# A change to a kernel

A Trainium2 kernel in raw Bass. Each change is traced through the code before it is run; then its result is given, and at the end why.

## The inputs

The reference program's inputs, by name, type and shape:

~~~text
x: float32 [8, 512, 512]
ctx_1024: float32 [8, 512, 512]
g_xattn: float32 [2]
g_ffn: float32 [2]
L0_xattn_W_Q: float32 [512, 512]
L0_xattn_b_Q: float32 [512]
L0_xattn_W_K: float32 [512, 512]
L0_xattn_b_K: float32 [512]
L0_xattn_W_V: float32 [512, 512]
L0_xattn_b_V: float32 [512]
L0_xattn_W_O: float32 [512, 512]
L0_xattn_b_O: float32 [512]
L0_ffn_w_gate: float32 [2048, 512]
L0_ffn_w_up: float32 [2048, 512]
L0_ffn_w_down: float32 [512, 2048]
L1_ffn_weight: float32 [512, 512]
L1_ffn_bias: float32 [512]
L1_ffn_delta_w: float32 [512, 16]
L1_ffn_delta_act: float32 [1]
~~~

## The kernel

This version passes the check below. Parts that the changes do not touch are left out, as marked.

~~~python
import concourse.bass as bass
import concourse.mybir as mybir
from contextlib import ExitStack
F32, F32R, BF16 = mybir.dt.float32, mybir.dt.float32r, mybir.dt.bfloat16
ALU = mybir.AluOpType
ACT = mybir.ActivationFunctionType
AX = mybir.AxisListType
P = 128
EPS = 1e-5
ROUND = 12582912.0
class Clock:
    def __init__(self, period, batches):
        self.period, self.batches, self.steps = period, batches, []
    def add(self, time, rank, name, *args):
        self.steps.append((time, rank, name, args))
    def order(self, late={}):
        placed = []
        for n, (time, rank, name, args) in enumerate(self.steps):
            time += late.get(name, 0)
            placed.append((time % self.period, rank, n, -(time // self.period), name, args))
        return [(shift, name, args) for _, _, _, shift, name, args in sorted(placed)]
    def run(self, engine, window, late={}):
        order = self.order(late)
        shifts = [shift for shift, _, _ in order]
        def emit(it):
            for shift, name, args in order:
                if not isinstance(it, int) or 0 <= it + shift < self.batches:
                    window(it, shift, name, args)
        lo, hi = max(1, -min(shifts)), self.batches - max(shifts)
        if hi - lo < 2:
            hi = lo
        for it in range(-max(shifts), lo):
            emit(it)
        if hi > lo:
            with engine.Fori(lo, hi) as it:
                emit(it)
        for it in range(hi, self.batches - min(shifts)):
            emit(it)
PASSED = {}
def wait_count(engine, sem, it, shift, per_batch, count, unit=1):
    offset = (shift * per_batch + count) * unit
    value = it * (per_batch * unit) + offset
    if isinstance(it, int):
        if value <= 0:
            return
    else:
        assert (1 + shift) * per_batch + count > 0
    window, reached = PASSED.get((id(engine), id(sem)), (None, 0))
    if window is it and reached >= offset:
        return
    PASSED[id(engine), id(sem)] = (it, offset)
    engine.wait_ge(sem, value)
def sync_wait(sp, held, *args):
    wait_count(sp, *args)
    sp.sem_inc(held, 1)
def clear_semaphores(nc):
    used = sorted(nc.released_uncleared_semaphores)
    first, last = used[0], used[-1]
    assert len(set(used)) == last - first + 1
    with nc.Block() as block:
        @block.sync
        def _(sp):
            sp.sem_clear(range(first, last + 1))
class Turns:
    def __init__(self, banks, users, batches, read_out):
        self.banks, self.users, self.batches, self.read_out = banks, users, batches, read_out
        self.turn = {key: n for n, (_, key) in enumerate(users)}
        assert len(users) % len(banks) == 0
    def bank(self, *key):
        return self.banks[self.turn[key] % len(self.banks)]
    def wait_free(self, engine, it, *key):
        n, back = self.turn[key] - len(self.banks), 0
        while back <= 3:
            while n < 0:
                n, back = n + len(self.users), back + 1
            shift, who = self.users[n]
            if not isinstance(it, int) or 0 <= it - back + shift < self.batches:
# ... lines 78 to 84 stand in the diff
    SCALE = float(DH) ** -0.5
    HI, LO = 0, 1
    Q, K = 0, 1
    STAGE = 4
    PASSES = [(HI, HI), (LO, HI), (HI, LO)]
    with ExitStack() as ctx:
        def sb(name, shape, dt):
            return ctx.enter_context(nc.sbuf_tensor("a_" + name, shape, dt))
        def pb(name):
            return ctx.enter_context(nc.psum_tensor("a_" + name, [P, 512], F32))
        def sem(name):
            return ctx.enter_context(nc.semaphore("a_" + name))
        w = {n: sb("w_" + n, [P, C, 2, D], F32R) for n in "qkv"}
        bias = sb("bias", [P, 3, G], F32)
        xt = sb("xt", [P, C, 2, S], F32R)
        ct = sb("ct", [P, C, 2, S], F32R)
        stage = sb("stage", [P, STAGE, D], F32)
        part = sb("part", [P, 2, 2, S], F32R)
        stack = sb("stack", [P, G, 2, J, S], F32R)
        v = sb("v", [P, T, D], F32)
# ... lines 105 to 120 stand in the diff
        mx = [pb("mx0"), pb("mx1")]
# ... lines 122 to 130 stand in the diff
        mt_full, mt_done = sem("mt_full"), sem("mt_done")
        mx_full, mx_done = sem("mx_full"), sem("mx_done")
        s_full, exp_done = sem("s_full"), sem("exp_done")
        pv_full, pv_copied, acc_done = sem("pv_full"), sem("pv_copied"), sem("acc_done")
# ... lines 135 to 142 stand in the diff
            @block.sync
            def _(sp):
                for n, (name, src) in enumerate((("q", w_q), ("k", w_k), ("v", w_v))):
                    sp.dma_start(probs[:, n], src.rearrange("(c p) e -> p c e", p=P)).then_inc(w_loaded, 16)
# ... lines 147 to 157 stand in the diff
                for n, name in enumerate("qkv"):
                    nc.scalar.activation(w[name][:, :, HI, :], probs[:, n], ACT.Copy).then_inc(w_hi, 1)
            @block.vector
            def _(dve):
# ... lines 162 to 168 stand in the diff
                                            ALU.subtract).then_inc(w_lo, 1)
                dve.wait_ge(w_lo, 3)
            @block.gpsimd
# ... lines 172 to 220 stand in the diff
            if kind == "t":
                wait_count(pe, t_hi, it, shift, 2 * T, n + 1)
                wait_count(pe, t_lo, it, shift, 2 * T, n + 1)
# ... lines 224 to 237 stand in the diff
                def window(it, shift, name, args):
                    b = it + shift
                    if name == "load":
                        i, = args
                        sync_wait(sp, held, t_full, it, shift, 2 * T, i - STAGE + 1)
# ... lines 243 to 267 stand in the diff
                        sync_wait(sp, held, biased, it, shift, G, g + 1)
                        sp.dma_start(attn_t[bass.ds(b, 1), g], attn[:, g % 2, :]).then_inc(stored[g % 2], 16)
                ck.run(sp, window)
                for s in stored:
                    sp.wait_ge(s, NB * G // 2 * 16)
            @block.tensor
            def _(pe):
                def window(it, shift, name, args):
                    if name == "t":
                        i, = args
                        if i < T:
                            wait_count(pe, ln_done, it, shift, T, i + 1)
                        else:
                            stage_wait(pe, it, shift, i)
                        turns.wait_free(pe, it, "t", i)
                        for c in range(C):
                            last = nc.tensor.transpose(turns.bank("t", i)[:, c * P:(c + 1) * P],
                                                       stage[:, i % STAGE, c * P:(c + 1) * P], ident[:])
                        last.then_inc(t_full, 1)
                    elif name == "qk":
                        g, side, c = args
                        if c == 0:
                            n = T if side == Q else 2 * T
                            wait_count(pe, t_hi, it, shift, 2 * T, n)
                            wait_count(pe, t_lo, it, shift, 2 * T, n)
                            turns.wait_free(pe, it, "qk", g, side)
                        src = xt if side == Q else ct
                        for n, (a, m) in enumerate(PASSES):
                            last = nc.tensor.matmul(turns.bank("qk", g, side)[:], w["qk"[side]][:, c, a, g * P:(g + 1) * P],
                                                    src[:, c, m, :], start=c == 0 and n == 0, stop=c == C - 1 and n == 2)
# ... lines 298 to 332 stand in the diff
                        wait_count(pe, exp_done, it, shift, G * T * J, g * T * J + (k + 1) * J)
                        if k == 0:
                            wait_count(pe, pv_copied, it, shift, G, g)
                        if g == 0:
                            wait_count(pe, v_done, it, shift, T, k + 1)
                        for j in range(J):
                            h = g * J + j
                            last = nc.tensor.matmul(pvb[DH * j:DH * (j + 1), :], v[:, k, h * DH:(h + 1) * DH], probs[:, k, j, :],
                                                    start=k == 0, stop=k == T - 1)
                        last.then_inc(pv_full, 1)
                    elif name == "den":
# ... lines 344 to 349 stand in the diff
                ck.run(pe, window)
            @block.scalar
            def _(act):
                def window(it, shift, name, args):
                    if name == "t":
                        i, = args
                        dst = xt if i < T else ct
                        if i == 0:
                            wait_count(act, qk_full, it, shift, 2 * G, -1)
                        if i == T:
                            wait_count(act, qk_full, it, shift, 2 * G, 0)
                            wait_count(act, v_full, it, shift, T, 0)
                        wait_count(act, t_full, it, shift, 2 * T, i + 1)
                        nc.scalar.activation(dst[:, :, HI, (i % T) * P:(i % T + 1) * P],
                                             turns.bank("t", i)[:].rearrange("p (c s) -> p c s", c=C), ACT.Copy).then_inc(t_hi, 1)
# ... lines 365 to 384 stand in the diff
                        wait_count(act, s_full, it, shift, G * T * J, g * T * J + i + 1)
                        if j == 0:
                            wait_count(act, pv_full, it, shift, G * T, (g - 1) * T + k + 1)
                            wait_count(act, acc_done, it, shift, G * (T - 1), (g - 1) * (T - 1) + max(k, 1))
                        nc.scalar.activation(probs[:, k, j, :], sc[i % 2][:], ACT.Exp, scale=SCALE).then_inc(exp_done, 1)
                    elif name == "pvcopy":
                        g, = args
                        wait_count(act, pv_full, it, shift, G * T, (g + 1) * T)
                        wait_count(act, attn_done, it, shift, G, g)
                        nc.scalar.activation(pv[:], pvb[:], ACT.Copy).then_inc(pv_copied, 1)
                    elif name == "bias":
                        g, = args
# ... lines 397 to 403 stand in the diff
                    if name == "ln1":
                        i, = args
                        stage_wait(dve, it, shift, i)
                        wait_count(dve, ln_mv, it, shift, T, i - T + 1)
                        nc.vector.bn_stats(stats[:, i, :], stage[:, i, :]).then_inc(ln_stats, 1)
                        wait_count(dve, ln_stats, it, shift, T, i + 1)
                        wait_count(dve, ln_done, it, shift, T, i - T + 1)
# ... lines 411 to 421 stand in the diff
                        wait_count(dve, t_hi, it, shift, 2 * T, i + 1)
                        at = slice((i % T) * P, (i % T + 1) * P)
                        nc.vector.tensor_tensor(dst[:, :, LO, at], turns.bank("t", i)[:].rearrange("p (c s) -> p c s", c=C),
                                                dst[:, :, HI, at].bitcast(F32), ALU.subtract).then_inc(t_lo, 1)
                    elif name == "qk" and args[2] == C - 1:
                        g, side, _ = args
                        wait_count(dve, qk_hi, it, shift, 2 * G, 2 * g + side + 1)
                        nc.vector.scalar_tensor_tensor(part[:, side, LO, :], turns.bank("qk", g, side)[:], bias[:, side, g:g + 1],
                                                       part[:, side, HI, :].bitcast(F32), ALU.add, ALU.subtract).then_inc(qk_lo, 1)
                    elif name == "max":
                        g, i = args
                        j, t = i // T, i % T
# ... lines 434 to 452 stand in the diff
                def window(it, shift, name, args):
                    if name == "ln1":
                        i, = args
                        wait_count(pool, ln_mv, it, shift, T, i + 1)
                        wait_count(pool, ln_rstd, it, shift, T, i - T + 1)
                        nc.gpsimd.tensor_tensor(veps[:, i:i + 1], mv[:, i, 1:2], eps[:], ALU.add).then_inc(ln_eps, 1)
                        wait_count(pool, ln_eps, it, shift, T, i + 1)
                        wait_count(pool, ln_done, it, shift, T, i - T + 1)
                        nc.gpsimd.tensor_tensor(rstd[:, i:i + 1], veps[:, i:i + 1], mhalf[:], ALU.pow).then_inc(ln_rstd, 1)
                    elif name == "acc":
                        g, k = args
                        wait_count(pool, exp_done, it, shift, G * T * J, g * T * J + (k + 1) * J)
                        if k == 1:
                            wait_count(pool, den_full, it, shift, G, g)
                        else:
# ... lines 468 to 473 stand in the diff
    D, O = w_o.shape[0], weight.shape[0]
    C, R = D // P, N // P
    BL = 32
    NBL = D // BL
    HI, LO = 0, 1
    EXP_BITS = 0x7F800000
# ... lines 480 to 482 left out
    W = R * 512 // CH
    RING = banks[4:7]
# ... lines 485 to 492 left out
    ident = k1("ident", [P, P])
# ... lines 494 to 503 left out
    def spread(ap):
        return ap.unsqueeze(2).broadcast_to([P, NBL, BL])
    with ExitStack() as sub:
        def tb(name, shape, dt=F32):
            return sub.enter_context(nc.sbuf_tensor("p_" + name, shape, dt))
        def sem(name):
            return sub.enter_context(nc.semaphore("p_" + name))
# ... lines 511 to 525 left out
        raw_loaded = [[sem(f"raw{n}_{c}") for c in range(CH)] for n in range(3)]
        linked, gated, tanh_done, exp_done, ident_done = (sem(n) for n in ("linked", "gated", "tanh", "exp", "ident"))
# ... lines 528 to 530 left out
        with nc.Block() as block:
            @block.sync
            def _(sp):
# ... lines 534 to 549 left out
            def _(pool):
                nc.gpsimd.memset(ident[:], 0.0).then_inc(ident_done, 1)
                pool.wait_ge(ident_done, 1)
                nc.gpsimd.affine_select(out=ident[:], in_=ident[:], compare_op=ALU.not_equal, fill=1.0, base=0,
                                        pattern=[[-1, P]], channel_multiplier=1).then_inc(ident_done, 1)
                pool.wait_ge(ident_done, 2)
            @block.scalar
            def _(act):
# ... lines 558 to 563 left out
                def keep(n, o):
                    u = n * R + o
                    act.wait_ge(turned, u + 1)
                    bank = RING[u % len(RING)][:].rearrange("p (c s) -> p c s", c=4)
# ... lines 568 to 596 left out
            def _(dve):
# ... lines 598 to 654 left out
            def _(pe):
# ... lines 656 to 676 left out
    return dict(wo=wo, wgu=wgu, wd=wd, bo=bo, coef=coef), dict(w1=w1, bf=bf, cact=cact, gates=gates, ident=ident, eps=eps, mhalf=mhalf, minus=minus)
def ffn_phase(nc, NB, banks, weights, x, attn_t, x_out):
    S, D = x.shape[1], x.shape[2]
    wo, wgu, wd, bo, coef, gates, ident, eps, mhalf = (weights[n] for n in ("wo", "wgu", "wd", "bo", "coef", "gates", "ident",
                                                                           "eps", "mhalf"))
    N = wgu.shape[3]
    T, C, M = S // P, D // P, N // 512
    R = N // P
    HI, LO = 0, 1
    PASSES = [(HI, HI), (LO, HI), (HI, LO)]
    X4 = 4
    QMAX = 127.0
    with ExitStack() as ctx:
        def sb(name, shape, dt):
            return ctx.enter_context(nc.sbuf_tensor("b_" + name, shape, dt))
        def sem(name):
            return ctx.enter_context(nc.semaphore("b_" + name))
        held = sem("held")
# ... lines 695 to 706 left out
        mv = sb("mv", [P, 2], F32)
        veps = sb("veps", [P, 1], F32)
        rstd = sb("rstd", [P, 1], F32)
        nbias = sb("nbias", [P, 1], F32)
# ... lines 711 to 717 left out
        stored = [sem(f"stored{i}") for i in range(2)]
        a_hi, a_lo, x_pre = sem("a_hi"), sem("a_lo"), sem("x_pre")
        o_full, x1_done = sem("o_full"), sem("x1_done")
        ln_stats, ln_mv, ln_eps, ln_rstd, ln_done = (sem(n) for n in ("ln_stats", "ln_mv", "ln_eps", "ln_rstd", "ln_done"))
        scaled, ln_bias = sem("scaled"), sem("ln_bias")
# ... lines 723 to 726 left out
        W = 100
        at = dict(load=-300, split=-255, o=-190, ln1=-168, norm=-138, quant=-100, xturn=-55, gu=0, gu_step=22,
                  hquant=92, hturn=115, hturn_step=22, down=203, store=230, x1=20, tanh=-3, hid=20, act_quant=12,
                  act_hquant=8, dve_turn=4, act_turn=4, x2=25, pool_split=12, pool_ln=10)
        ck = Clock(W * T, NB)
        for t in range(T):
            base = W * t
# ... lines 734 to 740 left out
        def read_out(pe, it, shift, who):
# ... lines 742 to 745 left out
        turns = Turns(banks[4:6], [(shift, (name, *args)) for shift, name, args in ck.order()
                                   if name in ("xturn", "hturn")], NB, read_out)
        with nc.Block() as block:
            @block.sync
            def _(sp):
                def window(it, shift, name, args):
# ... lines 752 to 767 left out
            def _(pe):
                def window(it, shift, name, args):
# ... lines 770 to 815 left out
            def _(act):
                def window(it, shift, name, args):
# ... lines 818 to 822 left out
                    elif name == "norm":
# ... lines 824 to 826 left out
                        nc.scalar.activation(xn[:, t % 2, :], x1[:, t % X4, :], ACT.Identity, scale=rstd[:],
                                             bias=nbias[:]).then_inc(ln_done, 1)
                    elif name == "quant":
                        wait_count(act, scaled, it, shift, T, t + 1)
                        nc.scalar.activation(xn[:, t % 2, :], xn[:, t % 2, :], ACT.Copy, scale=tok[:, t % X4, 3:4],
                                             bias=ROUND).then_inc(xq_ready, 1)
# ... lines 833 to 845 left out
                    elif name == "hquant":
                        wait_count(act, h_step, it, shift, T * 5, t * 5 + 4)
                        wait_count(act, hmax_done, it, shift, T * M, (t + 1) * M)
                        nc.scalar.activation(hid[:, t % 2, :], hid[:, t % 2, :], ACT.Copy, scale=htok[:, t % 2, 3:4],
                                             bias=ROUND).then_inc(hq_ready, 1)
# ... lines 851 to 860 left out
            def _(dve):
                def window(it, shift, name, args):
# ... lines 863 to 916 left out
                    elif name == "hquant":
                        k = htok[:, t % 2]
                        def step(n):
# ... lines 920 to 947 left out
            def _(pool):
                def window(it, shift, name, args):
# ... lines 950 to 965 left out
def final_phase(nc, NB, banks, weights, x, ctx_in, x_out):
    S, D = x.shape[1], x.shape[2]
    w1, bf, cact, gates, ident, eps, mhalf, minus = (weights[n] for n in ("w1", "bf", "cact", "gates", "ident", "eps",
                                                                          "mhalf", "minus"))
    T, C = S // P, D // P
    PAIR = 2
# ... lines 972 to 974 left out
    HI, LO = 0, 1
    PASSES = [(HI, HI), (LO, HI), (HI, LO)]
# ... lines 977 to 979 left out
    with ExitStack() as ctx:
        def sb(name, shape, dt):
            return ctx.enter_context(nc.sbuf_tensor("c_" + name, shape, dt))
        def sem(name):
            return ctx.enter_context(nc.semaphore("c_" + name))
        held = sem("held")
# ... lines 986 to 991 left out
        ct = sb("ct", [P, PAIR, C, 2, S], F32R)
# ... lines 993 to 996 left out
        probs = sb("probs", [P, R2, S], F32)
# ... lines 998 to 1005 left out
        mv = sb("mv", [P, 2, 2], F32)
        veps = sb("veps", [P, 2], F32)
        rstd = sb("rstd", [P, 2], F32)
        nmean = sb("nmean", [P, 2], F32)
        nbias = sb("nbias", [P, 2], F32)
# ... lines 1011 to 1013 left out
        stored = [sem(f"stored{i}") for i in range(R2)]
# ... lines 1015 to 1019 left out
        pv_full, row_recip, row_scaled, x3_done, x3_pre = sem("pv_full"), sem("row_recip"), sem("row_scaled"), sem("x3_done"), sem("x3_pre")
        unit_ready, scaled_y, quant_step = sem("unit_ready"), sem("scaled_y"), sem("quant_step")
        ln_nmean = [sem("ln1_nmean"), sem("ln2_nmean")]
        ln_bias = [sem("ln1_bias"), sem("ln2_bias")]
        scale_step, scaled, rounded, y_done = (sem(n) for n in ("scale_step", "scaled", "rounded", "y_done"))
        y_turned, yt_done, f_full, out_done = sem("y_turned"), sem("yt_done"), sem("f_full"), sem("out_done")
        W = 100
        at = dict(cload=-440, cload_step=99, cturn=-354, cturn_step=100, xload=-190, ln=-95, norm=-58, xturn=-44,
                  score=0, recip=40, pturn=42, pv=62, ln2=104, norm2=118, scale=139, scale_step=4, quant=165,
                  quant_step=11, yturn=251, ffn=337, store=351, max=26, exp=33, x3=26, out=18, act_turn=17,
                  dve_turn=12, pool_scale=6, pool_quant=8, pool_ln=0)
        ck = Clock(W * TT, NB // PAIR)
        for t in range(TT):
            base = W * t
            h, k = t // T, t % T
            first = W * T * h
# ... lines 1036 to 1047 left out
        def read_out(pe, it, shift, who):
            kind, t = who
            for s in {"cturn": (c_hi, c_lo), "xturn": (x_hi, x_lo), "pturn": (p_hi, p_lo), "yturn": (yt_done,)}[kind]:
                wait_count(pe, s, it, shift, TT, t + 1)
        turns = Turns(banks[0:4], [(shift, (name, *args)) for shift, name, args in ck.order()
                                   if name in ("cturn", "xturn", "pturn", "yturn")], NB // PAIR, read_out)
        with nc.Block() as block:
            @block.sync
            def _(sp):
                def window(it, shift, name, args):
# ... lines 1058 to 1075 left out
            def _(pe):
# ... lines 1077 to 1081 left out
                def window(it, shift, name, args):
# ... lines 1083 to 1130 left out
            def _(act):
                def split(name, it, t):
                    return turns.bank(name, t)[:].rearrange("p (c s) -> p c s", c=C)
                def window(it, shift, name, args):
# ... lines 1135 to 1143 left out
                    elif name == "norm":
# ... lines 1145 to 1148 left out
                        nc.scalar.activation((xn, y)[n][:, t % R2, :], xr[:, t % XR, :], ACT.Identity, scale=rstd[:, n:n + 1],
                                             bias=nbias[:, n:n + 1]).then_inc(ln[n][4], 1)
# ... lines 1151 to 1170 left out
            def _(dve):
# ... lines 1172 to 1174 left out
                def window(it, shift, name, args):
# ... lines 1176 to 1240 left out
                    elif name == "recip":
                        wait_count(dve, exp_done, it, shift, TT, t + 1)
                        wait_count(dve, row_scaled, it, shift, TT, t - 1)
                        nc.vector.reciprocal(row[:, t % R2, 2:3], row[:, t % R2, 1:2]).then_inc(row_recip, 1)
                    elif name == "pv":
                        wait_count(dve, row_scaled, it, shift, TT, t + 1)
                        wait_count(dve, pv_full, it, shift, TT, t + 1)
                        wait_count(dve, ln[0][4], it, shift, TT, t + 1)
                        nc.vector.scalar_tensor_tensor(xr[:, t % XR, :], bank_pv[:], row[:, t % R2, 3:4], xr[:, t % XR, :],
                                                       ALU.mult, ALU.add).then_inc(x3_done, 1)
                    elif name == "ffn":
                        wait_count(dve, f_full, it, shift, TT, t + 1)
                        wait_count(dve, x3_pre, it, shift, TT, t + 1)
                        wait_count(dve, stored[t % R2], it, shift, TT // R2, t // R2, 16)
                        nc.vector.scalar_tensor_tensor(xo[:, t % R2, :], bank_f[:], cact[:, 3:4], xr[:, t % XR, :],
                                                       ALU.mult, ALU.add).then_inc(out_done, 1)
                ck.run(dve, window, dict(score=at["max"], pv=at["x3"], ffn=at["out"], xturn=at["dve_turn"], pturn=at["dve_turn"], cturn=at["dve_turn"]))
            @block.gpsimd
            def _(pool):
                def window(it, shift, name, args):
                    t = args[0]
                    h, k = t // T, t % T
                    if name == "cturn":
                        wait_count(pool, cn_hi, it, shift, TT, t + 1)
                        nc.gpsimd.tensor_tensor(cn[:, h, k, LO, :], craw[:, t % R2, :], cn[:, h, k, HI, :].bitcast(F32),
                                                ALU.subtract).then_inc(cn_lo, 1)
                    elif name == "ln":
# ... lines 1268 to 1271 left out
                        wait_count(pool, ln_bias[n], it, shift, TT, t)
                        nc.gpsimd.tensor_tensor(veps[:, n:n + 1], mv[:, n, 1:2], eps[:], ALU.add).then_inc(s_eps, 1)
                        wait_count(pool, s_eps, it, shift, TT, t + 1)
                        wait_count(pool, s_done, it, shift, TT, t)
                        nc.gpsimd.tensor_tensor(rstd[:, n:n + 1], veps[:, n:n + 1], mhalf[:], ALU.pow).then_inc(s_rstd, 1)
                        nc.gpsimd.tensor_tensor(nmean[:, n:n + 1], mv[:, n, 0:1], minus[:], ALU.mult).then_inc(ln_nmean[n], 1)
                        wait_count(pool, s_rstd, it, shift, TT, t + 1)
                        wait_count(pool, ln_nmean[n], it, shift, TT, t + 1)
                        nc.gpsimd.tensor_tensor(nbias[:, n:n + 1], nmean[:, n:n + 1], rstd[:, n:n + 1], ALU.mult).then_inc(ln_bias[n], 1)
                    elif name == "recip":
                        wait_count(pool, row_recip, it, shift, TT, t + 1)
                        wait_count(pool, x3_done, it, shift, TT, t - 1)
                        nc.gpsimd.tensor_tensor(row[:, t % R2, 3:4], row[:, t % R2, 2:3], gates[:, 0, 1:2], ALU.mult).then_inc(row_scaled, 1)
                    elif name == "scale" and args[1] == 3:
                        wait_count(pool, scaled, it, shift, TT, t + 1)
                        wait_count(pool, scaled_y, it, shift, TT, t - 1)
                        nc.gpsimd.tensor_tensor(blk[:, t % R2, 3], blk[:, t % R2, 2], cact[:, 2:3].broadcast_to([P, NBL]),
                                                ALU.mult).then_inc(unit_ready, 1)
                        wait_count(pool, unit_ready, it, shift, TT, t + 1)
                        nc.gpsimd.tensor_tensor(blocks(y[:, t % R2, :]), blocks(y[:, t % R2, :]), spread(blk[:, t % R2, 3]),
                                                ALU.mult).then_inc(scaled_y, 1)
                        nc.gpsimd.tensor_tensor(xr[:, t % XR, :], xr[:, t % XR, :], bf[:], ALU.add).then_inc(x3_pre, 1)
                    elif name == "quant" and args[1] == 4:
                        wait_count(pool, rounded, it, shift, TT, t + 1)
                        wait_count(pool, scale_step, it, shift, TT * 3, 3 * t + 3)
                        nc.gpsimd.tensor_tensor(blocks(y[:, t % R2, :]), blocks(y[:, t % R2, :]), spread(blk[:, t % R2, 1]),
                                                ALU.mult).then_inc(y_done, 1)
                ck.run(pool, window, dict(scale=at["pool_scale"], quant=at["pool_quant"], ln=at["pool_ln"], cturn=at["dve_turn"]))
# ... lines 1300 to 1309 stand in the diff
        with ExitStack() as keep0:
            layer0, layer1 = prepare_weights(nc, banks, keep0, keep1, w_gate.shape[0], w_o, b_o, w_gate, w_up, w_down, w1, bias1,
                                             delta_w, delta_act, g_xattn, g_ffn)
            ffn_phase(nc, NB, banks, {**layer0, **layer1}, x, attn_t, x_mid)
        final_phase(nc, NB, banks, layer1, x_mid, ctx_in, out)
_INS = ["x", "ctx_1024", "g_xattn", "g_ffn", "L0_xattn_W_Q", "L0_xattn_b_Q", "L0_xattn_W_K", "L0_xattn_b_K",
        "L0_xattn_W_V", "L0_xattn_b_V", "L0_xattn_W_O", "L0_xattn_b_O", "L0_ffn_w_gate", "L0_ffn_w_up",
        "L0_ffn_w_down", "L1_ffn_weight", "L1_ffn_bias", "L1_ffn_delta_w", "L1_ffn_delta_act"]
_OUTS = [((8, 512, 512), "float32")]
def kernel(**inputs):
# ... lines 1320 to 1324 left out
    arrays, args = {}, []
    for name in _INS:
        a = _np.ascontiguousarray(inputs[name])
        arrays[f"in_{name}_dram"] = a
        args.append(nc.dram_tensor(f"in_{name}_dram", a.shape, _mybir.dt.from_np(a.dtype), kind="ExternalInput").ap())
    for i, (shape, dtype) in enumerate(_OUTS):
        dt = _mybir.dt.from_np(_np.dtype(dtype))
        args.append(nc.dram_tensor(f"out_{i}_dram", shape, dt, kind="ExternalOutput").ap())
# ... lines 1333 to 1336 left out
~~~

## The check

Each version is built for the chip and then run in the instruction-level simulator with its race detector on. The run must end, and the outputs must be finite and agree with the reference within bounds. A version can fail by a data race, a semaphore race, a deadlock, NaN or inf, wrong values, a read of memory that it has not written, or a refusal by the build. The simulator fills memory that was never written with NaN and refuses most reads of bytes that still belong to an earlier tile.

## Change 1, to the kernel above

~~~diff
--- before.py
+++ after.py
@@ -78,7 +78,7 @@
                 self.read_out(engine, it, shift - back, who)
                 return
             n -= len(self.banks)
-def attention_phase(nc, NB, x, ctx_in, w_q, b_q, w_k, b_k, w_v, b_v, spill, attn_t):
+def attention_phase(nc, NB, x, ctx_in, w_q, b_q, w_k, b_k, w_v, b_v, attn_t):
     S, D = x.shape[1], x.shape[2]
     DH = 32
     T, C, G, J = S // P, D // P, D // P, P // DH
@@ -105,16 +105,16 @@
         probs = sb("probs", [P, T, J, S], F32)
         acc = sb("acc", [P, J, S], F32)
         pv = sb("pv", [P, S], F32)
-        recip = sb("recip", [P, S], F32)
         attn = sb("attn", [P, 2, S], F32)
-        mrow = sb("mrow", [J, 2, S], F32R)
-        negmax = sb("negmax", [P, 2, T, J], F32)
+        mrow = sb("mrow", [J * T, 2, P], F32R)
+        negmax = sb("negmax", [P, 2, J, T], F32)
         ident = sb("ident", [P, P], F32)
         ones = sb("ones", [P, DH], F32)
         stats = sb("stats", [P, T, 6], F32)
         mv = sb("mv", [P, T, 2], F32)
         veps = sb("veps", [P, T], F32)
         rstd = sb("rstd", [P, T], F32)
+        nbias = sb("nbias", [P, T], F32)
         mhalf = sb("mhalf", [P, 1], F32)
         eps = sb("eps", [P, 1], F32)
         work = [pb("work0"), pb("work1")]
@@ -122,9 +122,10 @@
         sc = [pb("sc0"), pb("sc1")]
         pvb, den = pb("pvb"), pb("den")
         w_loaded, w_hi, w_lo = sem("w_loaded"), sem("w_hi"), sem("w_lo")
-        consts, consts2, rows_ready, rows_copied = sem("consts"), sem("consts2"), sem("rows_ready"), sem("rows_copied")
+        consts, consts2 = sem("consts"), sem("consts2")
         loaded = [sem(f"loaded{i}") for i in range(STAGE)]
-        ln_stats, ln_mv, ln_eps, ln_rstd, ln_done = (sem(n) for n in ("ln_stats", "ln_mv", "ln_eps", "ln_rstd", "ln_done"))
+        ln_stats, ln_mv, ln_eps, ln_rstd, ln_bias, ln_done = (sem(n) for n in ("ln_stats", "ln_mv", "ln_eps", "ln_rstd", "ln_bias",
+                                                                                "ln_done"))
         t_full, t_hi, t_lo = sem("t_full"), sem("t_hi"), sem("t_lo")
         qk_full, qk_hi, qk_lo = sem("qk_full"), sem("qk_hi"), sem("qk_lo")
         v_full, v_done = sem("v_full"), sem("v_done")
@@ -135,8 +136,8 @@
         den_full, recip_done, attn_done = sem("den_full"), sem("recip_done"), sem("attn_done")
         biased = sem("biased")
         held = sem("held")
-        spilled = [sem("spilled_q"), sem("spilled_k")]
-        stacked = [sem("stacked0"), sem("stacked1")]
+        stacked = [[sem(f"stacked{i}_{n}") for n in "qk"] for i in range(2)]
+        FILL = 3 * J * 16
         mrow_put = [sem("mrow0"), sem("mrow1")]
         stored = [sem("stored0"), sem("stored1")]
         with nc.Block() as block:
@@ -147,11 +148,7 @@
                 with nc.allow_non_contiguous_dma(reason="three bias vectors, once"):
                     for n, src in enumerate((b_q, b_k, b_v)):
                         sp.dma_start(bias[:, n, :], src.rearrange("(g p) -> p g", p=P)).then_inc(consts, 16)
-                sp.wait_ge(rows_ready, 1)
-                for g in range(G):
-                    sp.dma_start(stack[96:P, g, K].bitcast(F32), probs[96:P, 3]).then_inc(rows_copied, 16)
                 sp.wait_ge(consts, 48)
-                sp.wait_ge(rows_copied, 16 * G)
             @block.scalar
             def _(act):
                 act.wait_ge(w_loaded, 48)
@@ -162,7 +159,6 @@
                 nc.vector.memset(ones[:], 1.0)
                 nc.vector.memset(mhalf[:], -0.5)
                 nc.vector.memset(eps[:], EPS)
-                nc.vector.memset(stack[96:P, :, Q].bitcast(F32), 0.0)
                 for n, name in enumerate("qkv"):
                     dve.wait_ge(w_hi, n + 1)
                     nc.vector.tensor_tensor(w[name][:, :, LO, :], probs[:, n], w[name][:, :, HI, :].bitcast(F32),
@@ -172,49 +168,46 @@
             def _(pool):
                 nc.gpsimd.memset(ident[:], 0.0).then_inc(consts2, 1)
                 pool.wait_ge(consts2, 1)
-                nc.gpsimd.memset(probs[96:P, 3], 0.0).then_inc(consts2, 1)
-                pool.wait_ge(consts2, 2)
                 nc.gpsimd.affine_select(out=ident[:], in_=ident[:], compare_op=ALU.not_equal, fill=1.0, base=0,
                                         pattern=[[-1, P]], channel_multiplier=1).then_inc(consts2, 1)
+                pool.wait_ge(consts2, 2)
+                nc.gpsimd.memset(stack[96:97, :, K].bitcast(F32), 1.0).then_inc(consts2, 1)
                 pool.wait_ge(consts2, 3)
-                nc.gpsimd.affine_select(out=probs[96:P, 3], in_=probs[96:P, 3], compare_op=ALU.not_equal, fill=1.0,
-                                        base=0, pattern=[[1, J], [0, S]], channel_multiplier=-1).then_inc(rows_ready, 1)
-                pool.wait_ge(rows_ready, 1)
-        at = dict(load=-580, ln1=-544, ln2=-455, tx=-393, tx_step=7, tload=-20, tc=-340, tc_step=3, v=80, v_step=6,
-                  qk=-310, qk_step=6, spill=-8, fill=59, max=-165, mt=4, mrow=-5, score=60, pv=50, acc=52,
-                  pvcopy=180, den=231, recip=240, recip_step=10, norm=275, bias=285, store=290, dve_max=5, act_exp=5,
-                  act_turn=-1, dve_turn=6, act_qk=5, dve_qk=15, act_v=-1, pool_ln=42)
+        at = dict(load=-700, ln1=-660, norm=-615, ln_step=22, tx=-448, tc=-392, t_step=14, tload=5, v=-68, v_tile=42, v_step=10,
+                  max=-165, mt=20, mrow=10, score=60, pv=50, acc=52, pvcopy=182, den=231, recip=240, recip_step=10,
+                  normal=275, bias=300, store=306, dve_max=5, act_exp=5, act_norm=3, act_turn=4, dve_turn=10, act_qk=9, dve_qk=15,
+                  fill=22, act_v=9, act_mt=5, pool_ln=8)
+        qk_at = [[(-336, 13), (-284, 13)], [(-232, 10), (-192, 10)], [(-152, 10), (-112, 10)], [(102, 11), (146, 11)]]
         U = 10
         ck = Clock(G * T * J * U, NB)
         for i in range(T):
-            ck.add(at["load"] + i * U, 0, "load", i)
-            ck.add(at["ln1"] + i * U, 8, "ln1", i)
-            ck.add(at["ln2"] + i * U, 8, "ln2", i)
-            ck.add(at["tx"] + i * at["tx_step"], 1, "t", i)
-            ck.add(at["tx"] + i * at["tx_step"] + at["tload"], 9, "load", T + i)
-            ck.add(at["tc"] + i * at["tc_step"], 1, "t", T + i)
-            ck.add(at["v"] + i * at["v_step"], 2, "v", i)
+            ck.add(at["load"] + i * at["ln_step"], 9, "load", i)
+            ck.add(at["ln1"] + i * at["ln_step"], 8, "ln1", i)
+            ck.add(at["norm"] + i * at["ln_step"], 8, "norm", i)
+            ck.add(at["tx"] + i * at["t_step"], 1, "t", i)
+            ck.add(at["tx"] + i * at["t_step"] + at["tload"], 9, "load", T + i)
+            ck.add(at["tc"] + i * at["t_step"], 1, "t", T + i)
+            for c in range(C):
+                ck.add(at["v"] + i * at["v_tile"] + c * at["v_step"], 2, "v", i, c)
         for g in range(G):
             base = g * T * J * U
             for side in (Q, K):
-                first = base + at["qk"] + side * C * at["qk_step"]
+                first, step = qk_at[g][side]
                 for c in range(C):
-                    ck.add(first + c * at["qk_step"], 3, "qk", g, side, c)
-                last = first + (C - 1) * at["qk_step"] + at["dve_qk"]
-                ck.add(last + at["spill"], 9, "spill", g, side)
-                ck.add(last + at["fill"], 9, "fill", g, side)
+                    ck.add(first + c * step, 3, "qk", g, side, c)
+                ck.add(first + (C - 1) * step + at["fill"], 9, "fill", g, side)
             for i in range(T * J):
                 ck.add(base + at["max"] + i * U, 4, "max", g, i)
                 ck.add(base + at["score"] + i * U, 5, "score", g, i)
             ck.add(base + at["mt"], 0, "mt", g)
-            ck.add(base + at["mrow"], 9, "mrow", g)
+            ck.add(base + at["mt"] + at["mrow"], 9, "mrow", g)
             for k in range(T):
                 ck.add(base + at["score"] + J * k * U + at["pv"], 6, "pv", g, k)
                 if k:
                     ck.add(base + at["score"] + J * k * U + at["acc"], 7, "acc", g, k)
             for q in range(T):
                 ck.add(base + at["score"] + at["recip"] + q * at["recip_step"], 7, "recip", g, q)
-            for rank, name in ((7, "pvcopy"), (7, "den"), (8, "norm"), (8, "bias"), (9, "store")):
+            for rank, name in ((7, "pvcopy"), (7, "den"), (8, "normal"), (8, "bias"), (9, "store")):
                 ck.add(base + at["score"] + at[name], rank, name, g)
         def read_out(pe, it, shift, who):
             kind, n = who[0], who[1]
@@ -224,14 +217,19 @@
             elif kind == "qk":
                 wait_count(pe, qk_hi, it, shift, 2 * G, 2 * n + who[2] + 1)
                 wait_count(pe, qk_lo, it, shift, 2 * G, 2 * n + who[2] + 1)
-            elif kind == "v":
+            else:
                 wait_count(pe, v_done, it, shift, T, n + 1)
-            else:
-                wait_count(pe, mt_done, it, shift, G, n + 1)
-        turns = Turns(work, [(shift, (name, *args[:2])) for shift, name, args in ck.order()
-                             if name in ("t", "v", "mt") or (name == "qk" and args[2] == 0)], NB, read_out)
+        users = []
+        for shift, name, args in ck.order():
+            if name == "t":
+                users.append((shift, ("t", args[0])))
+            elif name in ("qk", "v") and args[-1] == 0:
+                users.append((shift, (name, *args[:-1])))
+        turns = Turns(work, users, NB, read_out)
         def stage_wait(engine, it, shift, i):
             wait_count(engine, loaded[i % STAGE], it, shift, 2 * T // STAGE, i // STAGE + 1, 16)
+        def fill_wait(engine, it, shift, g, side):
+            wait_count(engine, stacked[g % 2][side], it, shift, G // 2, g // 2 + 1, FILL)
         with nc.Block() as block:
             @block.sync
             def _(sp):
@@ -243,25 +241,18 @@
                         src = x if i < T else ctx_in
                         sp.dma_start(stage[:, i % STAGE, :], src[bass.ds(b, 1), (i % T) * P:(i % T + 1) * P, :])\
                             .then_inc(loaded[i % STAGE], 16)
-                    elif name == "spill":
+                    elif name == "fill":
                         g, side = args
                         sync_wait(sp, held, qk_lo, it, shift, 2 * G, 2 * g + side + 1)
-                        sync_wait(sp, held, stacked[g % 2], it, shift, G // 2, g // 2, 96)
-                        sp.dma_start(spill[g % 2, side].rearrange("h p s -> p h s"), part[:, side].bitcast(F32))\
-                            .then_inc(spilled[side], 16)
-                    elif name == "fill":
-                        g, side = args
-                        sync_wait(sp, held, spilled[side], it, shift, G, g + 1, 16)
                         sync_wait(sp, held, s_full, it, shift, G * T * J, (g - G + 1) * T * J)
                         for n, h in enumerate((HI, LO, HI) if side == Q else (HI, HI, LO)):
-                            sp.dma_start(stack[DH * n:DH * (n + 1), g, side].bitcast(F32),
-                                         spill[g % 2, side, h].rearrange("(j r) s -> r j s", j=J))\
-                                .then_inc(stacked[g % 2], 16)
+                            for j in range(J):
+                                sp.dma_start(stack[DH * n:DH * (n + 1), g, side, j, :].bitcast(F32),
+                                             part[DH * j:DH * (j + 1), side, h, :].bitcast(F32)).then_inc(stacked[g % 2][side], 16)
                     elif name == "mrow":
                         g, = args
                         sync_wait(sp, held, mt_done, it, shift, G, g + 1)
-                        sp.dma_start(stack[96:96 + J, g, Q].bitcast(F32),
-                                     mrow[:, g % 2, :].bitcast(F32).unsqueeze(1).broadcast_to([J, J, S]))\
+                        sp.dma_start(stack[96:97, g, Q].bitcast(F32), mrow[:, g % 2, :].bitcast(F32))\
                             .then_inc(mrow_put[g % 2], 16)
                     elif name == "store":
                         g, = args
@@ -298,35 +289,38 @@
                         if c == C - 1:
                             last.then_inc(qk_full, 1)
                     elif name == "v":
-                        i, = args
-                        turns.wait_free(pe, it, "v", i)
-                        for c in range(C):
-                            for n, (a, m) in enumerate(PASSES):
-                                last = nc.tensor.matmul(turns.bank("v", i)[:], ct[:, c, a, i * P:(i + 1) * P], w["v"][:, c, m, :],
-                                                        start=c == 0 and n == 0, stop=c == C - 1 and n == 2)
-                        last.then_inc(v_full, 1)
+                        i, c = args
+                        if c == 0:
+                            wait_count(pe, t_hi, it, shift, 2 * T, T + i + 1)
+                            wait_count(pe, t_lo, it, shift, 2 * T, T + i + 1)
+                            turns.wait_free(pe, it, "v", i)
+                        for n, (a, m) in enumerate(PASSES):
+                            last = nc.tensor.matmul(turns.bank("v", i)[:], ct[:, c, a, i * P:(i + 1) * P], w["v"][:, c, m, :],
+                                                    start=c == 0 and n == 0, stop=c == C - 1 and n == 2)
+                        if c == C - 1:
+                            last.then_inc(v_full, 1)
                     elif name == "max":
                         g, i = args
                         j, t = i // T, i % T
                         if i == 0:
-                            wait_count(pe, stacked[g % 2], it, shift, G // 2, g // 2 + 1, 96)
+                            fill_wait(pe, it, shift, g, Q)
+                            fill_wait(pe, it, shift, g, K)
                         wait_count(pe, mx_done, it, shift, G * T * J, g * T * J + i - 1)
                         nc.tensor.matmul(mx[i % 2][:], stack[0:96, g, Q, j, t * P:(t + 1) * P], stack[0:96, g, K, j, :],
                                          start=True, stop=True).then_inc(mx_full, 1)
                     elif name == "mt":
                         g, = args
                         wait_count(pe, mx_done, it, shift, G * T * J, (g + 1) * T * J)
-                        turns.wait_free(pe, it, "mt", g)
-                        for t in range(T):
-                            last = nc.tensor.transpose(turns.bank("mt", g)[0:J, t * P:(t + 1) * P], negmax[:, g % 2, t, :], ident[:])
-                        last.then_inc(mt_full, 1)
+                        wait_count(pe, recip_done, it, shift, G * T, (g - 1) * T)
+                        nc.tensor.transpose(den[0:J * T, 0:P], negmax[:, g % 2].rearrange("p j t -> p (j t)"), ident[:])\
+                            .then_inc(mt_full, 1)
                     elif name == "score":
                         g, i = args
                         k, j = i // J, i % J
                         if i == 0:
                             wait_count(pe, mrow_put[g % 2], it, shift, G // 2, g // 2 + 1, 16)
                         wait_count(pe, exp_done, it, shift, G * T * J, g * T * J + i - 1)
-                        nc.tensor.matmul(sc[i % 2][:], stack[:, g, K, j, k * P:(k + 1) * P], stack[:, g, Q, j, :],
+                        nc.tensor.matmul(sc[i % 2][:], stack[0:97, g, K, j, k * P:(k + 1) * P], stack[0:97, g, Q, j, :],
                                          start=True, stop=True).then_inc(s_full, 1)
                     elif name == "pv":
                         g, k = args
@@ -344,6 +338,7 @@
                         g, = args
                         wait_count(pe, acc_done, it, shift, G * (T - 1), (g + 1) * (T - 1))
                         wait_count(pe, recip_done, it, shift, G * T, g * T)
+                        wait_count(pe, mt_done, it, shift, G, g + 2)
                         for j in range(J):
                             last = nc.tensor.matmul(den[DH * j:DH * (j + 1), :], ones[:], acc[:, j, :], start=True, stop=True)
                         last.then_inc(den_full, 1)
@@ -365,20 +360,25 @@
                     elif name == "qk" and args[2] == C - 1:
                         g, side, _ = args
                         wait_count(act, qk_full, it, shift, 2 * G, 2 * g + side + 1)
-                        wait_count(act, spilled[side], it, shift, G, g, 16)
+                        fill_wait(act, it, shift, g - 1, side)
                         nc.scalar.activation(part[:, side, HI, :], turns.bank("qk", g, side)[:], ACT.Identity,
                                              bias=bias[:, side, g:g + 1]).then_inc(qk_hi, 1)
-                    elif name == "v":
+                    elif name == "norm":
                         i, = args
+                        wait_count(act, ln_rstd, it, shift, T, i + 1)
+                        wait_count(act, ln_bias, it, shift, T, i + 1)
+                        nc.scalar.activation(stage[:, i, :], stage[:, i, :], ACT.Identity, scale=rstd[:, i:i + 1],
+                                             bias=nbias[:, i:i + 1]).then_inc(ln_done, 1)
+                    elif name == "v" and args[1] == C - 1:
+                        i, _ = args
                         wait_count(act, v_full, it, shift, T, i + 1)
-                        if i == 0:
-                            wait_count(act, pv_full, it, shift, G * T, 0)
+                        wait_count(act, pv_full, it, shift, G * T, i + 1 - T)
                         nc.scalar.activation(v[:, i, :], turns.bank("v", i)[:], ACT.Copy).then_inc(v_done, 1)
                     elif name == "mt":
                         g, = args
                         wait_count(act, mt_full, it, shift, G, g + 1)
                         wait_count(act, mrow_put[g % 2], it, shift, G // 2, g // 2, 16)
-                        nc.scalar.activation(mrow[:, g % 2, :], turns.bank("mt", g)[0:J, :], ACT.Copy).then_inc(mt_done, 1)
+                        nc.scalar.activation(mrow[:, g % 2, :], den[0:J * T, 0:P], ACT.Copy).then_inc(mt_done, 1)
                     elif name == "score":
                         g, i = args
                         k, j = i // J, i % J
@@ -397,7 +397,7 @@
                         wait_count(act, attn_done, it, shift, G, g + 1)
                         nc.scalar.activation(attn[:, g % 2, :], attn[:, g % 2, :], ACT.Identity,
                                              bias=bias[:, 2, g:g + 1]).then_inc(biased, 1)
-                ck.run(act, window, dict(score=at["act_exp"], t=at["act_turn"], qk=at["act_qk"], v=at["act_v"]))
+                ck.run(act, window, dict(score=at["act_exp"], t=at["act_turn"], qk=at["act_qk"], v=at["act_v"], norm=at["act_norm"], mt=at["act_mt"]))
             @block.vector
             def _(dve):
                 def window(it, shift, name, args):
@@ -411,11 +411,12 @@
                         wait_count(dve, ln_eps, it, shift, T, i - T + 1)
                         dve.sem_inc(held, 1)
                         nc.vector.bn_aggr(mv[:, i, :], stats[:, i, :]).then_inc(ln_mv, 1)
-                    elif name == "ln2":
+                    elif name == "norm":
                         i, = args
                         wait_count(dve, ln_rstd, it, shift, T, i + 1)
-                        nc.vector.tensor_scalar(stage[:, i, :], stage[:, i, :], mv[:, i, 0:1], rstd[:, i:i + 1],
-                                                ALU.subtract, ALU.mult).then_inc(ln_done, 1)
+                        wait_count(dve, ln_done, it, shift, T, i - T + 1)
+                        nc.vector.scalar_tensor_tensor(nbias[:, i:i + 1], mv[:, i, 0:1], -1.0, rstd[:, i:i + 1],
+                                                       ALU.mult, ALU.mult).then_inc(ln_bias, 1)
                     elif name == "t":
                         i, = args
                         dst = xt if i < T else ct
@@ -434,19 +435,13 @@
                         wait_count(dve, mx_full, it, shift, G * T * J, g * T * J + i + 1)
                         if i == 0:
                             wait_count(dve, mt_full, it, shift, G, g - 1)
-                        nc.vector.tensor_reduce(negmax[:, g % 2, t, j:j + 1], mx[i % 2][:], axis=AX.X, op=ALU.max,
+                        nc.vector.tensor_reduce(negmax[:, g % 2, j, t:t + 1], mx[i % 2][:], axis=AX.X, op=ALU.max,
                                                 negate=True).then_inc(mx_done, 1)
                     elif name == "recip":
                         g, q = args
-                        wait_count(dve, attn_done, it, shift, G, g)
+                        wait_count(dve, stored[g % 2], it, shift, G // 2, g // 2, 16)
                         wait_count(dve, den_full, it, shift, G, g + 1)
-                        nc.vector.reciprocal(recip[:, q * P:(q + 1) * P], den[:, q * P:(q + 1) * P]).then_inc(recip_done, 1)
-                    elif name == "norm":
-                        g, = args
-                        wait_count(dve, recip_done, it, shift, G * T, (g + 1) * T)
-                        wait_count(dve, pv_copied, it, shift, G, g + 1)
-                        wait_count(dve, stored[g % 2], it, shift, G // 2, g // 2, 16)
-                        nc.vector.tensor_tensor(attn[:, g % 2, :], pv[:], recip[:], ALU.mult).then_inc(attn_done, 1)
+                        nc.vector.reciprocal(attn[:, g % 2, q * P:(q + 1) * P], den[:, q * P:(q + 1) * P]).then_inc(recip_done, 1)
                 ck.run(dve, window, dict(max=at["dve_max"], t=at["dve_turn"], qk=at["dve_qk"]))
             @block.gpsimd
             def _(pool):
@@ -468,6 +463,11 @@
                             wait_count(pool, acc_done, it, shift, G * (T - 1), g * (T - 1) + k - 1)
                         nc.gpsimd.tensor_tensor(acc[:], probs[:, 0] if k == 1 else acc[:], probs[:, k], ALU.add)\
                             .then_inc(acc_done, 1)
+                    elif name == "normal":
+                        g, = args
+                        wait_count(pool, recip_done, it, shift, G * T, (g + 1) * T)
+                        wait_count(pool, pv_copied, it, shift, G, g + 1)
+                        nc.gpsimd.tensor_tensor(attn[:, g % 2, :], pv[:], attn[:, g % 2, :], ALU.mult).then_inc(attn_done, 1)
                 ck.run(pool, window, dict(ln1=at["pool_ln"]))
 def prepare_weights(nc, banks, keep0, keep1, N, w_o, b_o, w_gate, w_up, w_down, weight, bias_in, delta_w, delta_act,
                     g_xattn, g_ffn):
@@ -1300,10 +1300,9 @@
 def build_program(nc, x, ctx_in, g_xattn, g_ffn, w_q, b_q, w_k, b_k, w_v, b_v, w_o, b_o, w_gate, w_up, w_down,
                   w1, bias1, delta_w, delta_act, out):
     NB, S, D = x.shape
-    spill = nc.dram_tensor("spill", [2, 2, 2, P, S], F32, kind="Internal").ap()
     attn_t = nc.dram_tensor("attn_t", [NB, D // P, P, S], F32, kind="Internal").ap()
     x_mid = nc.dram_tensor("x_mid", [NB, S, D], F32, kind="Internal").ap()
-    attention_phase(nc, NB, x, ctx_in, w_q, b_q, w_k, b_k, w_v, b_v, spill, attn_t)
+    attention_phase(nc, NB, x, ctx_in, w_q, b_q, w_k, b_k, w_v, b_v, attn_t)
     clear_semaphores(nc)
     with ExitStack() as keep1:
         banks = [keep1.enter_context(nc.psum_tensor(f"bank{n}", [P, 512], F32)) for n in range(8)]
~~~

### Trace

**Step 1. Hunks in order.**
- The signature drops `spill`.
- Buffers: `recip` goes; `mrow` becomes [J*T, 2, P], `negmax` [P, 2, J, T]; `nbias` is new.
- Semaphores: `rows_ready`, `rows_copied` and `spilled` go; `ln_bias` is new; `stacked` becomes 2x2 with `FILL = 3*J*16`.
- Setup: the one-hot rows go; Pool sets `stack[96:97, :, K]` to 1.0.
- The time table changes, with absolute `qk_at`; "v" is split by c.
- `turns` loses "mt".
- SP: no spill; `fill` is 12 DMAs from `part`; `mrow` writes one row.
- PE: "mt" goes to bank `den`; score uses rows 0:97; "den" gains a wait on `mt_done`.
- ACT takes the LayerNorm apply; DVE computes `nbias` and puts the reciprocal in `attn`; Pool multiplies.
- `build_program` drops the spill tensor.

**Step 2. Sizes.** The output is (8, 512, 512), so NB=8, S=D=512, T=C=G=J=4. One period is 4·4·4·10 = 640. Group g has base 160g.

**Step 3. Setup.** `consts2` goes 1 (memset), 2 (affine_select), 3 (row memset), and Pool waits for 1, 2, 3. Row 96 of K is written before the main block. Row 96 of Q is written by the `mrow` DMA before score reads it, through `mrow_put`. Rows 97 and up are no longer read, because score slices `0:97`.

**Step 4. Fill counts.** Each side of a group issues 3·4 = 12 DMAs of 16 each, 192 = FILL, on `stacked[g % 2][side]`. PE waits for (g//2+1)·192 with G//2 = 2 uses per batch. ACT's `fill_wait(act, it, shift, g - 1, side)` at g=0 names parity 1 with count 0, so the previous batch's g=3. That protects `part` before it is overwritten, and DVE's LO write follows through `qk_hi`. Destination rows DH·n+r come from `part` row DH·j+r, matching the old "(j r) s -> r j s".

**Step 5. Does the assertion in `wait_count` trip for the fill?** `first, step = qk_at[g][side]` is absolute, so g=3, K fills at 146+33+22 = 201, shift 0. Its `s_full` count is (3-4+1)·16 = 0, and 64+0 > 0 holds. For g=0, K: -284+39+22 = -223, shift 1, giving 128-48 > 0. No assertion there.

**Step 6. Turns.** Users are 8 "t", 8 "qk" and 4 "v": 20, divisible by 2 banks. The key for "v" is `("v", i)`, matching `turns.bank("v", i)`. `read_out`'s else branch now serves only "v".

**Step 7. LayerNorm.** DVE waits `ln_rstd` before reading `rstd` and `mv`; `ln_rstd` follows Pool's wait on `ln_mv`. ACT waits `ln_rstd` and `ln_bias`. The next batch's `nbias` waits `ln_done` at i-T+1. The scale and bias are [P,1] operands, legal on ScalarE, and the formula rstd·x − mean·rstd is the same normalisation.

**Step 8. mrow layout.** `negmax` flattened as j·4+t transposes to 16 rows by 128. The row written is [1, 4, 512] and the source [16, 128], both 2048 elements in the order j, t, s. The Trainium skill does not say whether unequal shapes of equal count are accepted; neighbouring DMAs already pair [1,128,512] with [128,512], which proves only that a unit dimension is tolerated. A small doubt remains.

**Step 9. Sharing of bank `den`.** Times: mt g at 160g+20, den g at 160g+291, recip g at 160g+300 to 330. PE order is mt0, mt1, den0, mt2, den1, mt3, den2, mt0 of the next batch (660), den3 (771).
- mt g waits `recip_done` ≥ 16b+4(g-1), so the reciprocals of g-2 have read the bank.
- den g waits `wait_count(pe, mt_done, it, shift, G, g + 2)`, so ACT has read mt g+1.

In steady state this orders every user of the bank, and no PSUM conflict appears.

**Step 10. What does that new wait ask at the ends?** The value is 4b+g+2.
- First batch, b=0, g=0: 2. mt0 and mt1 precede den0 on PE, so ACT supplies 2.
- Middle, b=3, g=3: 12+5 = 17, the 17th being mt0 of batch 4, already issued at 660 against 771.
- Last batch, b=7, g=3: 28+5 = 33.

**Step 11. How many increments are there?** The only increment is ACT's `nc.scalar.activation(mrow[:, g % 2, :], den[0:J * T, 0:P], ACT.Copy).then_inc(mt_done, 1)`, once per group per batch: 4·8 = 32. Is den3 of batch 7 really emitted? Its time 771 gives shift -1. `run` finishes with `range(hi, self.batches - min(shifts))`, which reaches it=8, and 0 ≤ 8-1 < 8 admits it. An mt at it=8 has shift 0, and 8 < 8 is false, so no 33rd mt exists.

**Step 12. Could `wait_count` drop the wait?** It returns early only for value ≤ 0 or when the same window already waited for an offset at least as high. In window it=8 the offset of den3 is -4+5 = 1, and the only other PE waits on `mt_done` in a window are those of den0 to den2, which are not emitted at it=8. Nothing caps the value at the total. So `wait_ge(mt_done, 33)` is emitted, and PE sits there for ever.

**Step 13. What follows on the other engines.** `den_full` never reaches 32, so DVE's recip for batch 7, g=3 waits, then Pool's "normal", ACT's "bias" and SP's last store. SP's final `sp.wait_ge(s, NB * G // 2 * 16)` on `stored[1]` cannot pass, and the block does not end. The removed code had no such forward-looking count: the old den wait list stops at `recip_done`, g·T.

**Step 14. Remaining places.** Recip into `attn[g % 2]` waits `stored` for g//2 uses, and Pool's in-place multiply waits all four quarters and `pv_copied`. V's ACT wait `pv_full` at i+1-T covers the last reader of `v[:, i]` in the previous batch (pv 3,0 at 590 against 611). `ct` is guarded by `qk_full` and `v_full` at i==T. Pool reads only SBUF. No race was found.

**Step 15. Weighing.** The fault certain on every schedule is PE's wait for `mt_done` 33 when only 32 increments exist, met in the drain of the attention phase. The only possible earlier stop is a build objection to the `mrow` DMA's shapes, unsupported by the printed lines. Forecast: the run hangs at the last batch's den for g=3.

Verdict before the run: it deadlocks (chance of passing: 4 in 100).

### Result

The version deadlocked.

~~~text
DeadlockException: Deadlock detected!
simulate(): machine quiescent with 26 timeline(s) still parked — deadlock:
  The program has branches, so an instruction said to be still to come may never run.
  Core 0: PE is stuck at I-3495 (Matmult, kernel.py:343): a_mt_done (Sem124) is 32 and must be >= 33. Everything found on this core that adds to it has run; ACT I-4602 (Activation, kernel.py:381) is the last in pr
~~~

## Trying a fix

Steps 10 to 12 found it: PE's `mt_done` wait asks 33, while ACT's last adder, I-4602, leaves Sem124 at 32; the message is cut after "last in pr". The repair drops only the wait for the absent 33rd mt.

~~~diff
--- before.py
+++ after.py
@@ -339,5 +339,6 @@
                         wait_count(pe, acc_done, it, shift, G * (T - 1), (g + 1) * (T - 1))
                         wait_count(pe, recip_done, it, shift, G * T, g * T)
-                        wait_count(pe, mt_done, it, shift, G, g + 2)
+                        if not isinstance(it, int) or (it + shift) * G + g + 1 < NB * G:
+                            wait_count(pe, mt_done, it, shift, G, g + 2)
                         for j in range(J):
                             last = nc.tensor.matmul(den[DH * j:DH * (j + 1), :], ones[:], acc[:, j, :], start=True, stop=True)
~~~

Only den 3 of batch 7 loses the wait; den 2 of that batch has already made PE wait for 32, so ACT's last read of bank `den` stays ordered. Inside `Fori` den 3 serves batches 0 to 4, so the missing mt is met only with an integer `it`. No count or space grows. The remaining risk is wrong values or a fault in the last steps or later phases, which the deadlock hid. Chance of passing: 88 in 100.

The patched version passed the check.

The run confirms that the attention phase now drains and that the later phases give values within bounds; the patched version was not run on a chip. The patch cures the fault: it drops a wait for a transpose that does not exist and leaves every other "den" as ordered as before. Nothing of the change and no overlap is given up, and the printed code shows no second place to mend.

## Why change 1 failed

The rule comes from the code and the message: a count above all the increments that a semaphore ever gets is never met. Before the change "den" had no wait that looked forward, because the transposes of "mt" went to the `work` banks under `turns`, and bank `den` held the denominators alone. There `wait_free` tests `it - back + shift` against `self.batches` when `it` is an integer. A chip would hang too; the Trainium skill's page on debugging hangs lists unsatisfiable semaphore waits as a usual cause.

The trace in hindsight. The forecast was right, by the right cause. Steps 10 and 11 decided it, and step 12 rightly found that nothing drops the wait. Recounted: den3 at 480+60+231 = 771, shift -1, emitted at it=8; mt0 of the next batch at 660; FILL 12·16 = 192; 20 users of two banks. Step 8's doubt over the `mrow` DMA is settled as far as build and simulator go: the program was built, and the patched version keeps that DMA and passed. Step 14's finding of no race agrees with that pass, which settles nothing about the chip. No second fault was named.

To carry over. When a wait in a software-pipelined loop counts an event of a later group or batch, compare its value at the last group of the last batch with the total number of increments the producer ever makes.
